# A change to a kernel

A Trainium2 kernel in raw Bass. Each change is traced through the code before it is run; then its result is given, and at the end why.

## The inputs

The reference program's inputs, by name, type and shape:

~~~text
L0_attn_h_t: float32 [8, 1024, 256]
L0_attn_W_DQ: float32 [256, 32]
L0_attn_b_DQ: float32 [32]
L0_attn_W_UQ: float32 [32, 1024]
L0_attn_b_UQ: float32 [1024]
L0_attn_W_DKV: float32 [256, 32]
L0_attn_b_DKV: float32 [32]
L0_attn_W_UK: float32 [32, 1024]
L0_attn_b_UK: float32 [1024]
L0_attn_W_UV: float32 [32, 1024]
L0_attn_b_UV: float32 [1024]
L0_attn_W_QR: float32 [32, 256]
L0_attn_b_QR: float32 [256]
L0_attn_W_KR: float32 [256, 32]
L0_attn_b_KR: float32 [32]
L0_attn_W_O: float32 [1024, 256]
L0_attn_b_O: float32 [256]
L0_ffn_g_info: float32 [12, 2, 256]
L0_ffn_W_qkv: float32 [256, 768]
L0_ffn_W_proj: float32 [256, 256]
L0_ffn_b_proj: float32 [256]
~~~

## The kernel

This version passes the check below. Parts that the changes do not touch are left out, as marked.

~~~python
import concourse.bass as bass
from concourse import mybir
from contextlib import ExitStack
F32 = mybir.dt.float32
F32R = mybir.dt.float32r
ALU = mybir.AluOpType
ACT = mybir.ActivationFunctionType
AX = mybir.AxisListType
B, S, D = 8, 1024, 256
HA, CA, DK = 8, 32, 128
HB, DB, REG = 16, 16, 5
P = 128
NC = S // P
HALF = S // 2
KD = D // P
QA_, QB_ = HA // 4, HB // 4
GA, GB = 2 * QA_, 2 * QB_
GROUPS = GA + GB
BIG = float(2.0 ** 60)
SCALE_A = float((DK + CA) ** -0.5)
SCALE_B = float(DB ** -0.5)
EPS = 1e-5
PART_K, PART_Q = (0, 0, 1), (0, 1, 0)
A_DIMS = 3 * CA
A_MAX_ROWS = A_DIMS + 2
A_ROWS = A_MAX_ROWS + 2 * HA
B_DIMS = 3 * DB
B_MAX_ROWS = B_DIMS + 2
B_ROWS = B_MAX_ROWS + 2
STEPS_A, STEPS_B = GA * NC, GB * NC
STEPS = STEPS_A + STEPS_B
PARTS = 4
STORES = ("cq", "qk0", "kt0", "kb", "qk1", "kt1", "qk2", "qk3")
RING = 4
# ... lines 35 to 41 stand in the diff
def max_units(kind, g):
    return [("m" + kind, g, a, c, kh, e) for c in range(4) for a in range(2) for kh in range(2) for e in range(2)]
def heads_of(kind, g):
    return (g // 2, g % 2) if kind == "a" else (g % QB_, g // QB_)
def pass_batch(b):
    more = b + 1 < B
    q = [("q", b, c) for c in range(NC)]
    s = [("x", b + 2)] if b + 2 < B else []
    s += [("lat", b, 0), ("lat", b, 1)] + ([("ln", b + 1)] if more else []) + (q[:2] if more else q)
    s += [("root", b + 1)] if more else [("cosroot", 6)]
    s += [("qk0", b, 0), ("qk0", b, 1), ("cq", b)]
    s += [("inv", b + 1)] if more else []
    s += [("first",)] if b == 1 else []
    s += [("cosroot", b - 2)] if b in (2, 4, 6) else []
    s += [("kt0", b, 0), ("kt0", b, 1)] + (q[2:4] if more else []) + [("kb", b, 0), ("kb", b, 1)]
    s += [("va", b), ("qk1", b, 0), ("qk1", b, 1)]
    s += [("v", b, c) for c in range(4)]
    s += [] if more else [("draw",)]
    s += [("kt1", b, 0), ("kt1", b, 1)] + (q[4:6] if more else [])
    s += [("t", b + 1, 0)] if more else []
    s += [("qk2", b, 0), ("qk2", b, 1)] + [("v", b, c) for c in range(4, NC)]
    s += [("t", b + 1, 1)] + q[6:] if more else [("mt", 0), ("mt", 1)]
    s += [("qk3", b, 0), ("qk3", b, 1)]
    lo = {2: 0, 4: 2, 6: 4, 7: 6}.get(b)
    if lo is not None:
        at = s.index(("kt0", b, 0) if more else ("qk0", b, 0))
        for part in range(COS_PARTS):
            s.insert(at + 1 + 2 * part, ("cos", lo, part))
    return s
def pass_jobs():
    extra = []
    for g in range(GA):
        units = max_units("a", g)
        extra += units[:2] + ([("fa", "a", g - 1)] if g else []) + units[2:]
    pairs = [extra[i:i + 2] for i in range(0, len(extra), 2)]
    out = [("t", 0, 0), ("t", 0, 1)]
    for b in range(B):
        jobs = pass_batch(b)
        if b >= 2:
            n = len(pairs) // (B - 2)
            mine = pairs[(b - 2) * n:(b - 1) * n] if b + 1 < B else pairs[(b - 2) * n:]
            if b + 1 == B:
                jobs.insert(len(jobs) - 4, ("fa", "a", GA - 1))
            for i in reversed(range(len(mine))):
                at = 3 + i * (len(jobs) - (4 if b + 1 < B else 10)) // len(mine)
# ... lines 87 to 153 stand in the diff
        of = 2 if len(slots) == STEPS_B and RV_AT <= k < RV_AT + NC // 2 else 3
        out += [(j, of) for part in step for j in part if j[0] != "rv" or j[1] == 0]
    return out
def index(jobs, used=(0, 0, 0, 0)):
    used, at, turn = list(used), {}, 0
    for j, of in jobs:
        bank = 2 if j[0] == "rv" else turn % of
        at[j] = bank, used[bank]
        used[bank] += 1
        turn = turn if j[0] == "rv" else bank + 1
    return at, tuple(used)
def less(a, b):
    return tuple(x - y for x, y in zip(a, b))
TAIL = [("po", c) for c in range(4, NC)]
PASS = pass_jobs()
# ... lines 169 to 174 stand in the diff
LOOP = less(U_A, R0)
R1 = tuple(x + (B - 1) * y for x, y in zip(R0, LOOP))
AT_LAST, U_LAST = index(banks(JOBS_LAST), R1)
AT_TAIL, _ = index([(j, 3) for j in TAIL], U_LAST)
class Spot:
    def __init__(self, at, b=None):
        (self.bank, self.fixed), self.b = at, b
    def before(self):
        return self.fixed if self.b is None else self.b * LOOP[self.bank] + self.fixed
    def upto(self):
        return self.fixed + 1 if self.b is None else self.b * LOOP[self.bank] + (self.fixed + 1)
def pass_spot(job):
    return Spot(AT_PASS[job])
def a_spot(n, b, job):
    return Spot(AT_A0[job]) if b is None else Spot(AT_A[job], b)
def b_spot(b, last, job):
    return Spot(AT_LAST[job]) if last else Spot(AT_B[job], b)
def dn_spot(n, i):
    if i + 1 < QUADS:
        return a_spot(n, n - 1 if n else None, ("dn", i))
    return b_spot(n, n + 1 == B, ("dn", i))
def tail_spot(job):
    return Spot(AT_TAIL[job])
class Tally:
# ... lines 199 to 209 left out
def program(nc, ctx, io, out):
# ... lines 211 to 217 left out
        return nc.dram_tensor(name, shape, F32, kind="Internal").ap()
# ... lines 219 to 235 left out
    KA = sb("KA", [P, HA, S], F32R)
    QA = sb("QA", [P, S], F32R)
# ... lines 238 to 243 left out
    XR = sb("XR", [P, NC // 2, D])
    OA = sb("OA", [P, QA_, S])
    OB = sb("OB", [P, PACK, S])
    OS = sb("OS", [P, HALF])
# ... lines 248 to 303 left out
    n2, dots, root, newton = [take(NH) for _ in range(4)]
# ... lines 305 to 339 left out
    st_out = [sem(f"st_out{i}") for i in range(RING)]
    va_out = [sem(f"va_out{i}") for i in range(2)]
    vb_out = sem("vb_out")
# ... lines 343 to 356 left out
    e_done = sem("e_done")
# ... lines 358 to 371 left out
    sha_in = sem("sha_in")
    shb_in = sem("shb_in")
# ... lines 374 to 387 left out
    NUSE = len(STORES) // RING
    LD_C, LD_A, LD_B, LD_Z = 4 * 16, 3 * 16, 16 * 16, 6 * 16
    def wait_apart(eng, what, count):
        eng.wait_ge(what, count)
        eng.sem_inc(passed, 1)
# ... lines 393 to 397 left out
    def ring_of(b, name):
        f = STORES.index(name)
        return f % RING, 16 * (NUSE * b + f // RING)
    block = ctx.enter_context(nc.Block())
    @block.sync
    def _(sp):
# ... lines 404 to 429 left out
        for h in range(HA):
            row = A_MAX_ROWS + 8 * (h // 4) + h % 4
            for w in range(2):
                sp.dma_start(KA[row + 4 * w:row + 4 * w + 1, h, :].bitcast(F32), one_row[0:1, :]).then_inc(sel_in, 16)
# ... lines 434 to 437 left out
        def store(b, name):
# ... lines 439 to 442 left out
            sp.dma_start(dst.rearrange("t p s -> p t s"), ring[buf][0:store_rows(name)]).then_inc(st_out[buf], 16)
        def stored(b, name):
            buf, base = ring_of(b, name)
            wait_apart(sp, st_out[buf], base + 16)
        def load_c(n):
            for i, part in enumerate(PART_Q):
                sp.dma_start(QA[CA * i:CA * i + CA].bitcast(F32), cq_d[n, part]).then_inc(ld_c, 16)
        def load_kb(n):
            sp.dma_start(KA[A_DIMS:A_MAX_ROWS].bitcast(F32), kb_d[n]).then_inc(ld_c, 16)
        def load_va(n):
            sp.dma_start(VA[:, :, :], va_d[n].rearrange("p (c i) -> p c i", c=NC)).then_inc(ld_va, 16)
        def load_vb(n):
            sp.dma_start(VB[:, :, :, :].rearrange("p c h d -> p (c h d)"), vb_d[n]).then_inc(ld_vb, 16)
        def load_a(n, q):
            for i, part in enumerate(PART_K):
                sp.dma_start(KA[CA * i:CA * i + CA, 4 * q:4 * q + 4].bitcast(F32),
                             kt_d[n, q, part].rearrange("(h i) s -> i h s", i=CA)).then_inc(ld_a[q], 16)
        def load_b(n, q):
            for side, dst, parts in ((0, QB, PART_Q), (1, KB, PART_K)):
                for e in range(2):
                    for i, part in enumerate(parts):
                        src = qk_d[n, q, part, 64 * side:64 * side + 64].rearrange("(a e d) s -> e d a s", a=2, e=2)
                        rows = slice(64 * e + DB * i, 64 * e + DB * i + DB)
                        sp.dma_start(dst[rows, 2 * q:2 * q + 2].bitcast(F32), src[e]).then_inc(ld_b[q], 16)
                    src = mask_rows[1 - side, :, n, :].unsqueeze(1).to_broadcast([2, 2, S])
                    rows = slice(64 * e + B_DIMS, 64 * e + B_MAX_ROWS)
                    sp.dma_start(dst[rows, 2 * q:2 * q + 2].bitcast(F32), src).then_inc(ld_b[q], 16)
        def shift(n, kind, g, spot):
            at = n * GROUPS + (g if kind == "a" else GA + g)
            slot = g % 2
            q, hf = heads_of(kind, g)
            cols = slice(hf * HALF, (hf + 1) * HALF)
# ... lines 475 to 480 stand in the diff
                             sh_d[slot].rearrange("w (h c) i -> (w h) (c i)", h=4)).then_inc(sha_in, 16)
            else:
                src = sh_d[slot].rearrange("w (e a c) i -> e w a (c i)", e=2, a=2)
                for e in range(2):
                    rows = slice(64 * e + B_MAX_ROWS, 64 * e + B_ROWS)
                    sp.dma_start(QB[rows, 2 * q:2 * q + 2, cols].bitcast(F32), src[e]).then_inc(shb_in, 16)
        def dens(n, kind, g):
            at = n * GROUPS + (g if kind == "a" else GA + g)
            slot = g % 2
            q, hf = heads_of(kind, g)
            cols = slice(hf * HALF, (hf + 1) * HALF)
            if kind == "a":
                for i in (2 * g, 2 * g + 1):
                    spot = dn_spot(n, i)
                    wait_apart(sp, m_free[spot.bank], spot.upto())
                sp.dma_start(den_d[slot].rearrange("w h s -> h w s"), DEN[0:P:32, :, :]).then_inc(den_out, 16)
                wait_apart(sp, den_out, at * 16 + 16)
                sp.dma_start(RC[:, slot, :, :], den_d[slot].rearrange("w h (r c) -> (h r) w c", c=16)
                             ).then_inc(rc_in, 16)
            else:
                wait_apart(sp, o_free, at + 1)
                src = OS[0:P:32, :] if q % 2 else OB[DB:P:32, q // 2, cols]
                sp.dma_start(den_d[slot, 0], src).then_inc(den_out, 16)
                wait_apart(sp, den_out, at * 16 + 16)
                sp.dma_start(RC[:, slot, 0, :], den_d[slot, 0].rearrange("h (r c) -> (h r) c", c=16)
                             ).then_inc(rc_in, 16)
        def recs(n, kind, g):
            at = n * GROUPS + (g if kind == "a" else GA + g)
            slot = g % 2
            wait_apart(sp, rc_done, at + 1)
            to = rec_d[slot] if kind == "a" else recb_d[slot, :, slot, :]
            sp.dma_start(to.rearrange("h (r c) -> h r c", c=16), RC[:, slot, 0, :]).then_inc(rec_out, 16)
            wait_apart(sp, rec_out, at * 16 + 16)
            if at >= 2:
                wait_apart(sp, o_done, at - 1)
            if kind == "a":
                src = rec_d[slot].unsqueeze(1).to_broadcast([4, 32, HALF])
            else:
                src = recb_d[slot].rearrange("h w s -> (h w) s").unsqueeze(1).to_broadcast([8, 16, HALF])
            sp.dma_start(RB[:, slot, :], src).then_inc(rb_in[slot], 16)
        def load_residual(b, f):
            wait_apart(sp, out_done, PRIMED + b * 32 + f * 16)
            sp.dma_start(XR[:, :, :], io["x"][b, f * HALF:(f + 1) * HALF, :].rearrange("(c p) d -> p c d", p=P)
                         ).then_inc(xr_in, 16)
# ... lines 525 to 529 left out
        def freed(b, q):
            wait_apart(sp, e_done, b * (2 * STEPS) + 2 * (STEPS_A + NC * (QB_ + q + 1)))
        def load_z(b):
# ... lines 533 to 535 left out
            for e in range(2):
# ... lines 537 to 540 left out
                for w in range(2):
                    to, of = lo + B_DIMS + w, lo + B_DIMS + 1 - w
                    sp.dma_start(dst[to:to + 1], src[of:of + 1]).then_inc(z_in, 16)
        def passing(j):
# ... lines 545 to 548 left out
            elif kind == "first":
                wait_apart(sp, sel_in, 2 * HA * 16)
                wait_apart(sp, zeros_in, 2 * 16)
                wait_apart(sp, ones_out, 16)
                for name in ("cq", "kt0", "kb", "kt1"):
                    stored(0, name)
                load_c(0)
                load_a(0, 0)
                load_kb(0)
                load_a(0, 1)
                wait_apart(sp, va_out[0], 16)
                load_va(0)
            elif kind == "cq":
                wait_apart(sp, cq_split, j[1] + 1)
                store(j[1], kind)
            elif kind in STORES and j[2] == 1:
                spot = pass_spot(j)
                wait_apart(sp, m_free[spot.bank], spot.upto())
                store(j[1], kind)
            elif kind == "va":
                b, spot = j[1], pass_spot(j)
                wait_apart(sp, m_free[spot.bank], spot.upto())
                sp.dma_start(va_d[b], VAs[:, b % 2, :]).then_inc(va_out[b % 2], 16)
            elif kind == "v" and j[2] == NC - 1:
                spot = pass_spot(j)
# ... lines 574 to 581 stand in the diff
            passing(j)
        def masks_out():
            for f in range(2):
                spot = pass_spot(("mt", f))
                wait_apart(sp, m_free[spot.bank], spot.upto())
            for s in range(2):
                sp.dma_start(mask_d[s], mask_f[:, s, :]).then_inc(mask_out, 16)
            wait_apart(sp, mask_out, 32)
            for e in range(2):
                sp.dma_start(KB[64 * e + B_MAX_ROWS:64 * e + 64, :, :].bitcast(F32),
# ... lines 592 to 665 stand in the diff
            a_steps(b + 1, b, True)
        b_steps(B - 1, True)
        dens(B - 1, "b", GB - 1)
        recs(B - 1, "b", GB - 1)
        store_out(B - 1, 1, [tail_spot(("po", c)) for c in range(4, NC)])
        wait_apart(sp, out_done, PRIMED + B * 32)
    @block.gpsimd
    def _(pool):
        nc.gpsimd.memset(ident[:, :], 0.0).then_inc(ident_in, 1)
        pool.wait_ge(ident_in, 1)
        nc.gpsimd.affine_select(out=ident[:, :], in_=ident[:, :], compare_op=ALU.not_equal, fill=1.0, base=0,
                                pattern=[[-1, P]], channel_multiplier=1).then_inc(const_ready, 1)
        fills = [(one_row[:, :], 1.0), (zero[:, :], 0.0), (KA[96:P].bitcast(F32), 0.0), (latT[96:97, :], 1.0),
                 (ones32[:, :], 1.0), (VB[:, :, :, :], 1.0), (QA[96:P, :].bitcast(F32), 1.0)]
        pool.wait_ge(const_ready, 1)
        for i, (where, value) in enumerate(fills):
            nc.gpsimd.memset(where, value).then_inc(filled, 1)
            pool.wait_ge(filled, i + 1)
        def normalise(b):
            i = b % 2
            pool.wait_ge(inv_done, b + 1)
            if b >= 2:
                pool.wait_ge(t_done, 2 * (b - 2) + 2)
            for f in range(2):
# ... lines 690 to 693 left out
        def split_cq(b):
# ... lines 695 to 698 left out
            if base:
                pool.wait_ge(st_out[buf], base)
# ... lines 701 to 713 left out
        def add_four(n, i, t):
# ... lines 715 to 722 left out
            wait_apart(pool, e_done, n * (2 * STEPS) + (2 * k + 2))
            nc.gpsimd.tensor_tensor(four, probs(k - 1) if t == 1 else four, probs(k), ALU.add).then_inc(summed, 1)
        def residual(b, f):
            part = XR[:, :, :]
            wait_apart(pool, xr_in, b * 32 + f * 16 + 16)
            nc.gpsimd.tensor_tensor(part, part, cst[:, :].unsqueeze(1).to_broadcast([P, 4, D]), ALU.add
                                    ).then_inc(xr_ready, 1)
        def scale(n, kind, g):
            at = n * GROUPS + (g if kind == "a" else GA + g)
# ... lines 732 to 734 left out
            wait_apart(pool, rb_in[slot], n * (GROUPS * 8) + ((g if kind == "a" else GA + g) // 2 * 16 + 16))
            wait_apart(pool, o_free, at + 1)
            if kind == "b" and q % 2:
                part, dst = OS[:, :], OB[:, q // 2, cols]
                nc.gpsimd.tensor_tensor(part, part, RB[:, slot, :], ALU.mult).then_inc(scaled, 1)
                wait_apart(pool, scaled, n * 4 + (g // 2 + 1))
                wait_apart(pool, o_done, n * GROUPS + (GA + g))
                nc.gpsimd.tensor_tensor(dst, dst, part, ALU.add).then_inc(o_done, 1)
# ... lines 743 to 745 left out
        def a_steps(n, b, before):
            for i in range(QUADS):
                add_four(n, i, 1)
                if i % 2 == 0:
                    if i >= 4:
                        scale(n, "a", i // 2 - 2)
                    elif before:
                        scale(b, "b", GB - 2 + i // 2)
                add_four(n, i, 2)
                add_four(n, i, 3)
                if not before and i == 3:
                    pool.wait_ge(st_out[3], NUSE * B * 16)
                    nc.gpsimd.memset(Z[:, :].bitcast(F32), 0.0).then_inc(z_clear, 1)
        def b_steps(b, last):
            n = b + 1
            residual(b, 0)
            for g in range(GB):
                if g < 2:
                    scale(b, "a", GA - 2 + g)
# ... lines 765 to 772 left out
        scale(B - 1, "b", GB - 2)
        scale(B - 1, "b", GB - 1)
    @block.scalar
    def _(act):
        def passing(j):
            kind = j[0]
            if kind == "t":
                _, b, f = j
# ... lines 781 to 790 left out
            elif kind == "q":
                _, b, c = j
# ... lines 793 to 800 left out
            elif kind in STORES and kind != "cq":
                _, b, hf = j
                spot, rows = pass_spot(j), store_rows(kind)
                buf, base = ring_of(b, kind)
                if hf == 0 and base:
                    act.wait_ge(st_out[buf], base)
# ... lines 807 to 809 left out
            elif kind == "v":
                _, b, c = j
# ... lines 812 to 814 left out
                elif c == 0:
                    act.wait_ge(vb_out, b * 16)
# ... lines 817 to 819 left out
            elif kind == "va":
                b, spot = j[1], pass_spot(j)
                if b >= 2:
                    act.wait_ge(va_out[b % 2], b // 2 * 16)
# ... lines 824 to 832 left out
        def exps(n, k, kind):
            step = n * STEPS + k
            if step >= 4:
                act.wait_ge(pv_done, step - 3)
                if 4 <= k < STEPS_A + 4:
                    j = k - 4
                    act.wait_ge(summed, n * (3 * QUADS) + (3 * (j // 4) + max(0, j % 4 - 1) + 1))
            for pair in range(2):
                act.wait_ge(s_full, n * (2 * STEPS) + (2 * k + pair + 1))
                nc.scalar.activation(probs(k)[:, 2 * pair:2 * pair + 2, :],
                                     Sg[pair][:, :].rearrange("p (j s) -> p j s", j=2), ACT.Exp,
                                     scale=SCALE_A if kind == "a" else SCALE_B).then_inc(e_done, 1)
        def take_out(n, kind, g):
            at = GA + g if kind == "b" else g
            q, hf = heads_of(kind, g)
            cols = slice(hf * HALF, (hf + 1) * HALF)
            act.wait_ge(pv_done, n * STEPS + NC * (at + 1))
            if kind == "a":
                nc.scalar.activation(OA[:, q, cols], O[:, :], ACT.Copy).then_inc(o_free, 1)
            elif q % 2:
                if g > 1:
                    act.wait_ge(o_done, n * GROUPS + (at - 1))
# ... lines 855 to 857 left out
        def take_dens(n, i):
            spot, at = dn_spot(n, i), n * GROUPS + i // 2
            if i % 2 == 0 and (n or i):
                last = at - 1 if i else (n - 1) * GROUPS + (GA - 1)
# ... lines 862 to 864 left out
        def a_steps(n, b, before):
            for k in range(STEPS_A):
                exps(n, k, "a")
                if k == 0 and before:
                    take_out(b, "b", GB - 1)
# ... lines 870 to 873 left out
        def b_steps(b, last):
            for k in range(STEPS_B):
                exps(b, STEPS_A + k, "b")
                if k == 0:
                    take_out(b, "a", GA - 1)
# ... lines 879 to 882 left out
                if k in (RS_AT, RS_AT + 1):
                    hf, spot = k - RS_AT, b_spot(b, last, ("rs", k - RS_AT))
# ... lines 885 to 887 left out
                if k == RT_AT - 2:
# ... lines 889 to 891 left out
                if k in (RT_AT, RT_AT + 1):
                    hf, spot = k - RT_AT, b_spot(b, last, ("rt", k - RT_AT))
# ... lines 894 to 901 left out
        take_out(B - 1, "b", GB - 1)
    @block.tensor
    def _(pe):
        mm = nc.tensor.matmul
        def passing(j):
            kind = j[0]
            if kind == "t":
                _, b, f = j
# ... lines 910 to 921 left out
            if kind in ("ma", "fa", "mt"):
                job(j, spot, 0, None)
                return
            if spot.fixed:
                pe.wait_ge(m_free[spot.bank], spot.before())
            m, b = M4[spot.bank], j[1]
            if kind in ("lat", "qk0", "qk1", "qk2", "qk3"):
# ... lines 929 to 936 left out
                for k in range(KD):
                    done = mm(m[0:rows, :], w[:, k, :], xnT[b % 2][:, k, hf * HALF:(hf + 1) * HALF],
                              start=(k == 0), stop=(k == KD - 1))
            elif kind in ("kt0", "kt1", "kb"):
# ... lines 941 to 944 left out
                done = mm(m[0:store_rows(kind), :], lhs, latT[0:97, hf * HALF:(hf + 1) * HALF], start=True, stop=True)
# ... lines 946 to 949 left out
            elif kind == "q":
                for k in range(KD):
                    done = mm(m[:, 0:D + HB], xnT[b % 2][:, k, j[2] * P:(j[2] + 1) * P], wq_x[:, k, :],
                              start=(k == 0), stop=(k == KD - 1))
            elif kind == "v":
                for k in range(KD):
                    done = mm(m[:, 0:D], xnT[b % 2][:, k, j[2] * P:(j[2] + 1) * P], Wqkv[:, k, 2 * D:3 * D],
                              start=(k == 0), stop=(k == KD - 1))
            done.then_inc(m_full[spot.bank], 1)
        def job(j, spot, n, b, last_batch=False):
# ... lines 960 to 962 left out
            elif not (spot.b is None and spot.fixed == 0):
                pe.wait_ge(m_free[spot.bank], spot.before())
            m = M4[spot.bank]
            if kind in ("ma", "mb"):
                _, g, a, c, kh, e = j
# ... lines 968 to 971 left out
                if kind == "ma":
# ... lines 973 to 975 left out
                    done = mm(m[:, :], QA[0:A_MAX_ROWS, at:at + P], KA[0:A_MAX_ROWS, 4 * q + 2 * a + e, keys],
                              start=True, stop=True)
                else:
# ... lines 979 to 981 left out
                    done = mm(m[:, :], QB[rows, 2 * q + a, at:at + P], KB[rows, 2 * q + a, keys],
                              start=True, stop=True)
            elif kind == "fa":
                pe.wait_ge(nm_ready, n * GROUPS + ((j[2] if j[1] == "a" else GA + j[2]) + 1))
# ... lines 986 to 990 left out
            elif kind == "rs":
                if j[1] == 0:
                    pe.wait_ge(z_in, n * LD_Z + LD_Z)
                for i in range(2 * QB_):
                    done = mm(m[:, :], Z[:, 144 * i - 16 * i:144 * i - 16 * i + P],
# ... lines 996 to 1002 left out
            elif kind == "rv":
                c = j[1]
                rt = b_spot(n, last_batch, ("rt", c // 4))
                pe.wait_ge(m_free[rt.bank], rt.upto())
                for q in range(QB_):
                    for jj in range(4):
                        h = 4 * q + jj
                        done = mm(m[32 * jj:32 * jj + 32, 8 * q:8 * q + 8], of_v(c, h),
                                  PRT[:, c, 8 * h:8 * h + 8], start=(c == 0 and q == 0), stop=(c == NC - 1),
                                  skip_group_check=True)
                if c + 1 < NC:
                    return
            elif kind == "dn":
                i = j[1]
                pe.wait_ge(summed, n * (3 * QUADS) + (3 * i + 3))
                for jj in range(4):
                    done = mm(m[32 * jj:32 * jj + 32, :], ones32[:, :], SUM[:, i % 2, jj, :], start=True, stop=True,
                              skip_group_check=True)
            elif kind == "po":
                if j[1] == 0:
                    pe.wait_ge(reg_fix, n + 1)
                if j[1] == NC // 2:
                    pe.wait_ge(o_done, n * GROUPS + GROUPS)
                at = j[1] * P
                for q in range(QA_):
                    mm(m[:, 0:D], OA[:, q, at:at + P], NA[:, q, :], start=(q == 0), stop=False)
# ... lines 1029 to 1035 stand in the diff
            step = k if kind == "a" else STEPS_A + k
            if c == 0 and pair == 0:
                if kind == "a":
                    pe.wait_ge(sha_in, max(GA, n * GA + (g + 1)) * 16)
                else:
# ... lines 1041 to 1047 stand in the diff
                else:
                    rows = slice(64 * e, 64 * e + B_ROWS)
                    last = mm(to, KB[rows, 2 * q + pair, ks], QB[rows, 2 * q + pair, qs], start=True, stop=True)
            last.then_inc(s_full, 1)
        def values(n, k, kind):
            g, c = k // NC, k % NC
            q, _ = heads_of(kind, g)
            step = k if kind == "a" else STEPS_A + k
            if c == 0 and not (n == 0 and step == 0):
                pe.wait_ge(o_free, n * GROUPS + step // NC)
            elif c == 0:
                pe.wait_ge(m_free[3], U_PASS[3])
            if step == 0:
                pe.wait_ge(ld_va, n * 16 + 16)
            elif step == STEPS_A:
                pe.wait_ge(ld_vb, n * 16 + 16)
            pe.wait_ge(e_done, n * (2 * STEPS) + (2 * step + 2))
            for jj in range(4):
                lhs = VA[:, c, :] if kind == "a" else of_v(c, 4 * q + jj)
                last = mm(O[32 * jj:32 * jj + 32, :], lhs, probs(step)[:, jj, :], start=(c == 0), stop=(c == NC - 1),
                          skip_group_check=True)
            last.then_inc(pv_done, 1)
        def of_batch(j, n, b):
            own = j[0] in ("mb", "dn", "rs", "rt", "rv", "po") or (j[0] == "fa" and j[1] == "b")
            return b if own else n
        pe.wait_ge(const_ready, 1)
        for j in PASS[:2]:
# ... lines 1075 to 1077 left out
        for h in range(HA):
            g = Sg[0][0:97, 64 * h:64 * h + 33]
            mm(g, Lp[:, h, :], Rp[:, h, :], start=True, stop=False)
            last = mm(g, sel[0:CA, :], KRp[0:CA, h, :], start=False, stop=True)
        last.then_inc(setup_pe, 1)
        for h in range(HA):
            j, q = h % 4, h // 4
            last = mm(M[1 + q][32 * j:32 * j + 32, 0:D], Wuv[:, h, :], Wo[:, h, :], start=True, stop=True)
        last.then_inc(setup_pe, 1)
        pe.wait_ge(setup_dve, 1)
        for h in range(HA):
            last = mm(M[0][:, 0:D], buvb[:, h, :], Wo[:, h, :], start=(h == 0), stop=(h == HA - 1))
        last.then_inc(setup_pe, 1)
        pe.wait_ge(setup_dve, 2)
        for j in PASS[2:]:
            passing(j)
        def a_steps(n, b, before):
            slots = JOBS_A if before else JOBS_A0
            def some(k, part):
                for j in slots[k][part]:
                    job(j, a_spot(n, b, j), b if j[0] == "po" else n, b)
            for k in range(STEPS_A):
                some(k, 0)
                scores(n, k, "a", 0)
                some(k, 1)
                scores(n, k, "a", 1)
                some(k, 2)
                if k:
                    values(n, k - 1, "a")
                elif before:
                    values(b, STEPS_B - 1, "b")
                some(k, 3)
        def b_steps(b, last):
            n = b + 1
            slots = JOBS_LAST if last else JOBS_B
            def some(k, part):
                for j in slots[k][part]:
                    at = ("rv", 0) if j[0] == "rv" else j
# ... lines 1116 to 1124 stand in the diff
                else:
                    values(b, STEPS_A - 1, "a")
                some(k, 3)
        a_steps(0, None, False)
        for b in range(B - 1):
            b_steps(b, False)
            a_steps(b + 1, b, True)
        b_steps(B - 1, True)
        values(B - 1, STEPS_B - 1, "b")
        for j in TAIL:
            job(j, tail_spot(j), B - 1, B - 1, True)
    @block.vector
    def _(dve):
        v = nc.vector
        own = Tally(dve, chain)
        def inverse(y, x, t, ready=None):
            for link in (lambda: v.reciprocal(y, y),
                         lambda: v.tensor_tensor(t, y, y, ALU.mult),
                         lambda: v.tensor_tensor(t, t, x, ALU.mult),
                         lambda: v.tensor_scalar(t, t, -0.5, 1.5, ALU.mult, ALU.add)):
                own.link(link())
                own.settle()
            last = v.tensor_tensor(y, y, t, ALU.mult)
            if ready is None:
                own.link(last)
# ... lines 1150 to 1206 left out
        def cosines(lo, part):
# ... lines 1208 to 1210 left out
            if part == 0:
# ... lines 1212 to 1214 left out
            if part == 0:
                own.link(v.reciprocal(y[:, 0:half], y[:, 0:half]))
            elif part == 1:
                own.link(v.reciprocal(y[:, half:2 * half], y[:, half:2 * half]))
            elif part == 2:
                own.link(v.tensor_tensor(t, y, y, ALU.mult))
            elif part == 3:
                own.link(v.tensor_tensor(t, t, x, ALU.mult))
            elif part == 4:
                own.link(v.tensor_scalar(t, t, -0.5, 1.5, ALU.mult, ALU.add))
            elif part == 5:
                own.link(v.tensor_tensor(y, y, t, ALU.mult))
            elif part == 6:
# ... lines 1228 to 1259 left out
        def passing(j):
# ... lines 1261 to 1271 left out
            elif kind in ("ma", "fa", "mt"):
                job(j, pass_spot(j), 0, None)
            elif kind == "lat":
                _, b, hf = j
# ... lines 1276 to 1283 left out
            elif kind in STORES and kind != "cq":
                _, b, hf = j
# ... lines 1286 to 1292 left out
            elif kind == "q" and j[2] % 4 == 3:
                _, b, c = j
# ... lines 1295 to 1298 left out
        def job(j, spot, n, b):
# ... lines 1300 to 1304 left out
            if kind in ("ma", "mb"):
                _, g, a, c, kh, e = j
                unit = 8 * a + 4 * e + c if kind == "ma" else 8 * e + 4 * a + c
# ... lines 1308 to 1311 left out
            elif kind == "fa":
                at = j[2] if j[1] == "a" else GA + j[2]
                if not (n == 0 and at == 0):
                    dve.wait_ge(sh_out, n * (GROUPS * 16) + at * 16)
# ... lines 1316 to 1327 left out
        def invert(n, kind, g):
            at = n * GROUPS + (g if kind == "a" else GA + g)
# ... lines 1330 to 1335 left out
        def peak(b, last):
            rs = b_spot(b, last, ("rs", 1))
# ... lines 1338 to 1341 left out
        def registers(b, last, part):
            if part == 0:
                rv = b_spot(b, last, ("rv", 0))
# ... lines 1345 to 1347 left out
            elif part == 1:
                own.settle()
                own.link(v.reciprocal(rt1[:, :, :, :], rt1[:, :, :, :]))
            elif part == 2:
# ... lines 1352 to 1358 left out
        def fix(b):
            wait_apart(dve, or_ready, b + 1)
            wait_apart(dve, o_done, b * GROUPS + (GA + QB_))
# ... lines 1362 to 1365 left out
        def a_steps(n, b, before):
            slots = JOBS_A if before else JOBS_A0
            for k in range(STEPS_A):
                for j in (j for part in slots[k] for j in part):
                    job(j, a_spot(n, b, j), b if j[0] == "po" else n, b)
                if k == 5 and before:
                    invert(b, "b", GB - 1)
                if k >= 15 and k % NC == 7:
                    invert(n, "a", k // NC - 1)
        def b_steps(b, last):
            n = b + 1
            slots = JOBS_LAST if last else JOBS_B
            for k in range(STEPS_B):
                if k == 44:
                    fix(b)
                for j in (j for part in slots[k] for j in part):
                    own_batch = j[0] in ("mb", "dn", "rs", "rt", "rv", "po") or (j[0] == "fa" and j[1] == "b")
                    job(j, b_spot(b, last, ("rv", 0) if j[0] == "rv" else j), b if own_batch else n, b)
                if k == RS_AT + 3:
                    peak(b, last)
                if 0 <= k - RX_AT < 4:
                    registers(b, last, k - RX_AT)
                if k == 7:
                    invert(b, "a", GA - 1)
# ... lines 1390 to 1392 left out
        n0, per = own.n, GROUPS + 1 + 5 + GA
        for b in range(B - 1):
# ... lines 1395 to 1397 left out
            assert own.n == per, (own.n, per)
        own.base, own.n = (B - 1) * per + n0, 0
        b_steps(B - 1, True)
        invert(B - 1, "b", GB - 1)
# ... lines 1402 to 1408 left out
    at = {k[len("L0_attn_"):]: v for k, v in a.items() if k.startswith("L0_attn_")}
# ... lines 1410 to 1450 left out
~~~

## The check

Each version is built for the chip and then run in the instruction-level simulator with its race detector on. The run must end, and the outputs must be finite and agree with the reference within bounds. A version can fail by a data race, a semaphore race, a deadlock, NaN or inf, wrong values, a read of memory that it has not written, or a refusal by the build. The simulator fills memory that was never written with NaN and refuses most reads of bytes that still belong to an earlier tile.

## Change 1, to the kernel above

~~~diff
--- before.py
+++ after.py
@@ -35,7 +35,8 @@
 COS_PARTS = 8
 SILENT = ("x", "t", "ln", "root", "inv", "cq", "first", "cosroot", "cos", "draw")
 PRIMED = 1
-RS_AT, RT_AT, RV_AT, RX_AT = 3, 9, 12, 17
+RS_AT, RT_AT, RV_AT, RX_AT = 5, 11, 14, 19
+PO_B, PO_A = (45, 47, 53, 55), (13, 14, 15, 16)
 QUADS = STEPS_A // 4
 PACK = QB_ // 2
 ROOT_OPS = 5
@@ -87,67 +88,71 @@
                 jobs[at:at] = mine[i]
         out += jobs
     return out
-def place(s, at, kind, nxt):
-    units = max_units(kind, nxt)
-    for i in range(NC):
-        step, (u0, u1, u2, u3) = s[at + i], units[4 * i:4 * i + 4]
-        if len(s) == STEPS_B and at + i < 2:
-            step[1] += [u0]
-            step[2] = [u1] + step[2]
-            step[3] += [u2, u3]
-        elif len(s) == STEPS_B and kind == "a":
-            step[0] += [u0, u1]
-            step[2] = [u2, u3] + step[2]
-        elif len(s) == STEPS_B:
-            step[0] += [u0, u1]
-            step[1] += [u2]
-            step[2] = [u3] + step[2]
-        elif kind == "a":
-            step[1] += [u0]
-            step[2] = [u1] + step[2] + [u2]
-            step[3] += [u3]
-        else:
-            step[2] += [u0, u1]
-            step[3] += [u2, u3]
+def unit_slots():
+    few = {RS_AT, RS_AT + 1, RT_AT, RT_AT + 1, *range(RV_AT, RV_AT + NC // 2), *PO_B}
+    counts_a = [4 if k in PO_A else 5 for k in range(STEPS_A)]
+    rest = (GROUPS * 4 * NC - sum(counts_a) - 3 * len(few), STEPS_B - len(few))
+    counts_b, i = [], 0
+    for k in range(STEPS_B):
+        counts_b.append(3 if k in few else (i + 1) * rest[0] // rest[1] - i * rest[0] // rest[1])
+        i += k not in few
+    order = [("a", 2), ("a", 3)] + [("b", g) for g in range(GB)] + [("a", 0), ("a", 1)]
+    stream = [u for kind, g in order for u in max_units(kind, g)]
+    units, ends, at = [], [[] for _ in range(STEPS)], 0
+    for k, n in enumerate(counts_a + counts_b):
+        units.append(stream[at:at + n])
+        for i in range(at, at + n):
+            if i % (4 * NC) == 4 * NC - 1:
+                kind, g = order[i // (4 * NC)]
+                ends[(k + 1) % STEPS].append(("fa", kind, g))
+        at += n
+    assert at == len(stream)
+    return units, ends
+UNITS, FA = unit_slots()
+def lay(step, units, fa, sizes, behind):
+    i, n = sizes[0], sizes[0] + sizes[1]
+    step[0] += units[:i]
+    step[1] += units[i:n]
+    step[2] = fa + (units[n:] + step[2] if behind else step[2] + units[n:])
 def jobs_b(more):
     s = [[[] for _ in range(PARTS)] for _ in range(STEPS_B)]
-    for g in range(GB):
-        if g + 1 < GB:
-            s[g * NC + 1][2].append(("fa", "b", g + 1))
-        elif more:
-            s[g * NC + 1][2].append(("fa", "a", 0))
     s[3][3].append(("dn", QUADS - 1))
     for hf in range(2):
         s[RS_AT + hf][2].append(("rs", hf))
         s[RT_AT + hf][2].append(("rt", hf))
     for c in range(NC):
         s[RV_AT + c // 2][2].append(("rv", c))
-    for c, at in enumerate((45, 47, 53, 55)):
+    for c, at in enumerate(PO_B):
         s[at][2].append(("po", c))
-    for g in range(GB):
-        if g + 2 < GB:
-            place(s, g * NC, "b", g + 2)
-        elif more:
-            place(s, g * NC, "a", g + 2 - GB)
+    for k in range(STEPS_B):
+        units = [u for u in UNITS[STEPS_A + k] if more or u[0] == "mb"]
+        fa = [j for j in FA[STEPS_A + k] if more or j[1] == "b"]
+        registers = RV_AT <= k < RV_AT + NC // 2
+        sizes = (2, 0) if registers or (units and units[0][0] == "ma") else (2, 1)
+        lay(s[k], units, fa, sizes, registers)
     return s
 def jobs_a(first):
     s = [[[] for _ in range(PARTS)] for _ in range(STEPS_A)]
-    for g in range(GA):
-        if g + 1 == GA:
-            s[g * NC + 1][2].append(("fa", "b", 0))
-        elif not first:
-            s[g * NC + 1][2].append(("fa", "a", g + 1))
     for i in range(QUADS - 1):
         s[4 * i + 7][3].append(("dn", i))
     if not first:
-        for c, at in enumerate((13, 14, 15, 16)):
+        for c, at in enumerate(PO_A):
             s[at][2].append(("po", 4 + c))
-    for g in range(GA):
-        if g + 2 >= GA:
-            place(s, g * NC, "b", g + 2 - GA)
-        elif not first:
-            place(s, g * NC, "a", g + 2)
+    for k in range(STEPS_A):
+        units = [u for u in UNITS[k] if not first or u[0] == "mb"]
+        fa = [j for j in FA[k] if not first or j[1] == "b"]
+        sizes = (2, 1) if units and units[0][0] == "ma" else (2, 0) if k in PO_A else (3, 0)
+        lay(s[k], units, fa, sizes, False)
     return s
+def halves_order(slots):
+    out = []
+    for step in slots:
+        pair, last = [], 1
+        for part in step[0:2]:
+            last = part[-1][5] if part and part[-1][0] == "mb" else last
+            pair.append((1 - last, last))
+        out.append(pair)
+    return out
 def banks(slots):
     out = []
     for k, step in enumerate(slots):
@@ -169,6 +174,7 @@
 AT_PASS, U_PASS = index([(j, 4) for j in PASS if j[0] not in SILENT])
 JOBS_A0, JOBS_A = jobs_a(True), jobs_a(False)
 JOBS_B, JOBS_LAST = jobs_b(True), jobs_b(False)
+ORDER_B, ORDER_LAST = halves_order(JOBS_B), halves_order(JOBS_LAST)
 AT_A0, R0 = index(banks(JOBS_A0), U_PASS)
 AT_B, U_B = index(banks(JOBS_B), R0)
 AT_A, U_A = index(banks(JOBS_A), U_B)
@@ -475,6 +481,10 @@
             wait_apart(sp, m_free[spot.bank], spot.upto())
             sp.dma_start(sh_d[slot].rearrange("w p i -> p w i"), sh[:, :, :]).then_inc(sh_out, 16)
             wait_apart(sp, sh_out, at * 16 + 16)
+            if kind == "a" and n * GA + g:
+                wait_apart(sp, sha_in, (n * GA + g) * 16)
+            elif kind == "b" and n * GB + g:
+                wait_apart(sp, shb_in, (n * GB + g) * 32)
             if kind == "a":
                 row = A_MAX_ROWS + 8 * q
                 sp.dma_start(QA[row:row + 8, cols].bitcast(F32),
@@ -574,8 +584,6 @@
                 wait_apart(sp, m_free[spot.bank], spot.upto())
                 sp.dma_start(vb_d[j[1]], VB[:, :, :, :].rearrange("p c h d -> p (c h d)")).then_inc(vb_out, 16)
             elif kind == "fa":
-                if j[2]:
-                    wait_apart(sp, sha_in, j[2] * 16)
                 shift(0, "a", j[2], pass_spot(j))
         prime(sp, out_done)
         for j in PASS:
@@ -592,74 +600,80 @@
                              ones_d.unsqueeze(1).to_broadcast([64 - B_MAX_ROWS, 2 * QB_, S])).then_inc(ones_in, 16)
             wait_apart(sp, ones_in, 32)
         def a_steps(n, b, before):
-            for g in range(GA):
-                if not before and g == 0:
-                    for i in range(2):
-                        wait_apart(sp, va_out[i], B // 2 * 16)
-                    masks_out()
-                    load_b(0, 0)
-                    wait_apart(sp, vb_out, B * 16)
-                    load_vb(0)
-                kind, nxt = ("a", g + 1) if g + 1 < GA else ("b", 0)
-                if before or kind == "b":
-                    shift(n, kind, nxt, a_spot(n, b, ("fa", kind, nxt)))
-                if g:
-                    dens(n, "a", g - 1)
-                elif before:
-                    dens(b, "b", GB - 1)
-                if before:
-                    if g == 0:
+            for k in range(STEPS_A):
+                for _, kind, g in FA[k]:
+                    if before or kind == "b":
+                        shift(n, kind, g, a_spot(n, b, ("fa", kind, g)))
+                if not before:
+                    if k == 0:
+                        for i in range(2):
+                            wait_apart(sp, va_out[i], B // 2 * 16)
+                        masks_out()
+                        load_b(0, 0)
+                        wait_apart(sp, vb_out, B * 16)
+                        load_vb(0)
+                    if k == 8:
+                        load_b(0, 1)
+                        for i in range(RING):
+                            wait_apart(sp, st_out[i], NUSE * B * 16)
+                    if k == 16:
+                        load_b(0, 2)
+                    if k == 24:
+                        load_b(0, 3)
+                else:
+                    if k == 1:
+                        dens(b, "b", GB - 1)
+                    if k == 5:
+                        recs(b, "b", GB - 1)
+                    if k == 7:
                         freed(b, 3)
                         load_b(n, 3)
+                    if k == 16:
                         wait_apart(sp, pv_done, b * STEPS + STEPS)
                         load_vb(n)
-                    if g == 2:
+                    if k == 18:
                         store_out(b, 1, [a_spot(n, b, ("po", c)) for c in range(4, NC)])
-                if g == 3:
+                if k == 25:
                     load_z(n)
-                if g:
-                    recs(n, "a", g - 1)
-                elif before:
-                    recs(b, "b", GB - 1)
-                if not before and g == 1:
-                    load_b(0, 1)
-                if not before and g == 2:
-                    for i in range(RING):
-                        wait_apart(sp, st_out[i], NUSE * B * 16)
-                    load_b(0, 2)
-                    load_b(0, 3)
+                if k >= NC and k % NC == 4:
+                    dens(n, "a", k // NC - 1)
+                if k >= NC and k % NC == 7:
+                    recs(n, "a", k // NC - 1)
         def b_steps(b, last):
             n = b + 1
-            for g in range(GB):
-                if g + 1 < GB:
-                    shift(b, "b", g + 1, b_spot(b, last, ("fa", "b", g + 1)))
-                elif not last:
-                    shift(n, "a", 0, b_spot(b, last, ("fa", "a", 0)))
-                if g:
-                    dens(b, "b", g - 1)
-                else:
+            for k in range(STEPS_B):
+                for _, kind, g in FA[STEPS_A + k]:
+                    if kind == "b":
+                        shift(b, "b", g, b_spot(b, last, ("fa", "b", g)))
+                    elif not last:
+                        shift(n, "a", g, b_spot(b, last, ("fa", "a", g)))
+                if k >= NC and k % NC == 1:
+                    dens(b, "b", k // NC - 1)
+                if k == 2:
+                    load_residual(b, 0)
+                if k == 4:
                     dens(b, "a", GA - 1)
-                if g == 0:
-                    load_residual(b, 0)
+                if k == 7:
+                    recs(b, "a", GA - 1)
                 if not last:
-                    if g == 1:
+                    if k == 10:
                         wait_apart(sp, pv_done, b * STEPS + STEPS_A)
                         load_c(n)
-                        load_a(n, 0)
                         load_kb(n)
                         load_va(n)
-                    if g == 2:
+                    if k == 16:
+                        load_a(n, 0)
+                    if k == 24:
                         load_a(n, 1)
-                    if g > 4:
-                        freed(b, g - 5)
-                        load_b(n, g - 5)
-                if g == 7:
+                    if k > 5 * NC and k % NC == 2:
+                        freed(b, k // NC - 5)
+                        load_b(n, k // NC - 5)
+                if k == 57:
                     store_out(b, 0, [b_spot(b, last, ("po", c)) for c in range(4)])
+                if k == 59:
                     load_residual(b, 1)
-                if g:
-                    recs(b, "b", g - 1)
-                else:
-                    recs(b, "a", GA - 1)
+                if k >= NC and k % NC == 5:
+                    recs(b, "b", k // NC - 1)
         a_steps(0, None, False)
         for b in range(B - 1):
             b_steps(b, False)
@@ -1029,7 +1043,7 @@
                 for q in range(PACK):
                     done = mm(m[:, 0:D], OB[:, q, at:at + P], Wp[:, q, :], start=False, stop=(q == PACK - 1))
             done.then_inc(m_full[spot.bank], 1)
-        def scores(n, k, kind, pair):
+        def scores(n, k, kind, pair, order=(0, 1)):
             g, c = k // NC, k % NC
             q, hf = heads_of(kind, g)
             qs, ks = slice(hf * HALF, (hf + 1) * HALF), slice(c * P, (c + 1) * P)
@@ -1041,7 +1055,7 @@
                     pe.wait_ge(shb_in, n * (GB * 32) + (g + 1) * 32)
             if not (n == 0 and step == 0):
                 pe.wait_ge(e_done, n * (2 * STEPS) + (2 * step + pair - 1))
-            for e in ((0, 1) if kind == "a" or pair == 0 else (1, 0)):
+            for e in order:
                 to = Sg[pair][:, e * HALF:(e + 1) * HALF]
                 if kind == "a":
                     last = mm(to, KA[0:A_ROWS, 4 * q + 2 * pair + e, ks], QA[0:A_ROWS, qs], start=True, stop=True)
@@ -1116,9 +1130,9 @@
                     job(j, b_spot(b, last, at), of_batch(j, n, b), b, last)
             for k in range(STEPS_B):
                 some(k, 0)
-                scores(b, k, "b", 0)
+                scores(b, k, "b", 0, (ORDER_LAST if last else ORDER_B)[k][0])
                 some(k, 1)
-                scores(b, k, "b", 1)
+                scores(b, k, "b", 1, (ORDER_LAST if last else ORDER_B)[k][1])
                 some(k, 2)
                 if k:
                     values(b, k - 1, "b")
~~~

### Trace

1. The hunks, in order.
 - Constants: RS_AT, RT_AT, RV_AT, RX_AT become 5, 11, 14, 19; PO_B and PO_A are new.
 - Job layout: `place` goes. `unit_slots`, `lay`, `UNITS` and `FA` spread the `ma`/`mb` units (M banks) and place `fa` where a group's units end. `halves_order` is new.
 - `ORDER_B` and `ORDER_LAST` are built.
 - `shift`: waits on `sha_in` or `shb_in` are added before the DMA into QA or QB; the `sha_in` wait in `passing` is dropped.
 - SP `a_steps` and `b_steps`: everything is keyed by step k instead of group g (KA, QA, QB, KB, VA, VB, XR loads; dens, recs, stores).
 - `scores`: the order of the two e halves becomes an argument, passed in the B steps.

2. Unit counts. HA=8 gives QA_=2 and GA=4; QB_=4 and GB=8; GROUPS=12; NC=8; STEPS_A=32, STEPS_B=64, STEPS=96. The stream holds 12*32 = 384 units. `counts_a` is 28*5+4*4 = 156. `few` = {5,6,11,12,14,15,16,17,45,47,53,55}, 12 steps, so 36 units. `rest` is (192, 52), and the 52 other steps telescope to 192. 156+36+192 = 384, so `assert at == len(stream)` holds.

3. Where `fa` falls. The order is a2, a3, b0..b7, a0, a1.
 - a2 ends at index 31. Step 6 holds 30..34, so `FA[7]` gets a2.
 - a3 ends at 63. Step 12 holds 60..64, so `FA[13]` gets a3.
 - b0 ends at 95. Steps 13 to 16 hold 65..80 and step 19 holds 91..95, so `FA[20]`.
 - b1 ends at 127, in step 26 (126..130), so `FA[27]`.
 - b2 ends at 159. B step 0 holds 156..158 and B step 1 holds 159..162, so `FA[34]`, B step 2.
 - a1 ends at 383, in the last B step, and `(k + 1) % STEPS` gives `FA[0]`, the first A step of the next batch.
 Scores of a1, a2, a3, b0, b1, b2 start at A 8, 16, 24 and B 0, 8, 16. Each `fa` precedes its use.

4. Is the shift counter still ordered? The new wait before writing group (n, g) of kind a is `(n * GA + g) * 16`. For n=1, g=2 it asks 96, and six earlier A shifts give 6*16. For b, each shift makes two increments of 16 and the wait asks 32 per earlier shift. PE waits for `max(GA, n * GA + (g + 1)) * 16`, met only after group g's own DMA. The dropped wait of `passing` is carried by the new line in `shift`. This closes.

5. Does a shift write QA while scores read it? The shift writes `QA[row:row + 8, cols]` with `row = A_MAX_ROWS + 8 * q`. A_MAX_ROWS is 98 and A_ROWS is 98+16 = 114, so q=0 owns rows 98..105 and q=1 owns rows 106..113. Scores read `QA[0:A_ROWS, qs]`: all 114 rows of one column half, whatever q is. `heads_of("a", g)` gives g0=(0, half 0), g1=(0, half 1), g2=(1, half 0), g3=(1, half 1). A shift therefore needs no running group on its column half. Before the change, group g+1's shift ran during group g, whose half is the other one.

6. Group by group after the change.
 - a1 at A step 0 writes half 1 while group 0 reads half 0. No overlap.
 - a2 at A step 7 writes half 0. Group 0 also reads half 0, but `fa` lies in `step[2]`, and `some(k, 2)` follows `scores(n, k, "a", 1)`. Step 7 is group 0's last, so no half-0 read follows until step 16, which waits on `sha_in`. The Trainium skill's TensorE page says matmuls complete in program order, so `fa` finishing implies the step 7 scores finished, and SP waits through `m_free[spot.bank]`. This closes.
 - a3 at A step 13 writes rows 106..113 of columns 512..1023. Group 1 runs in steps 8..15 and reads rows 0..113 of those columns. PE still issues scores 14 and 15 after the step 13 `fa`, so eight matmuls read bytes the shift DMA writes.

7. Does anything hold the a3 DMA until scores 15 are done? The SP chain for n=1 at k=13 is `wait_apart(sp, m_free[spot.bank], spot.upto())`, the DMA to `sh_d`, `wait_apart(sp, sh_out, at * 16 + 16)`, then `wait_apart(sp, sha_in, (n * GA + g) * 16)`, which is 7*16 = 112. The first shows the step 13 `fa` was consumed. The second shows the DRAM write landed. The third shows older shifts landed. None depends on `s_full`, `e_done` or `pv_done` of steps 14 and 15. Earlier SP work in the loop does not either: `dens(n, "a", 0)` at k=12 waits for `dn` 0 and 1 (steps 7 and 11), and `store_out` comes only at k=18.

8. Does PE wait in the other direction? Scores wait on `sha_in` only when `c == 0 and pair == 0`, for group 1 at step 8 with (4+2)*16 = 96. Steps 14 and 15 have c=6 and c=7 and wait only on `e_done`. The a3 increment to 128 is required first at step 24. Thus the reads and the DMA are unordered both ways. Zero selectors in KA for the other q may hide a value change, but the bytes are still read while written.

9. Does the first batch escape? In `a_steps(0, None, False)` a-kind shifts are skipped because they ran in `passing`. The first exposed A phase is n=1, and the pattern recurs for n=2..7.

10. The B side: `QB[rows, 2 * q:2 * q + 2, cols]` is written per q, and scores read `QB[rows, 2 * q + pair, qs]`. b2 is written at B step 2 while b0 (q=0) runs, so the slices are disjoint. b4 shares q=0 with b0, but in the other column half. This closes.

11. Loads. `load_a(n, 0)` at B 16 and `load_a(n, 1)` at B 24 follow `pv_done` of STEPS_A, waited at B 10. The first `ma` a0 unit is index 320, offset 164 of B's 228, well after. `freed` at B 42, 50, 58 waits for groups 4, 5, 6, the last users of q 0, 1, 2, and A 7 does q=3. `mb` units of b4 (offsets 36..67) are behind long before B 42. No fault appears.

12. Registers: `rv` runs at B 14..17 on bank 2 while other jobs rotate over two banks, by `RV_AT <= k < RV_AT + NC // 2`. `registers` starts at 19 and `fix` at 44 precedes the first `po` at 45. `halves_order` only reorders two matmuls with separate 512-column halves; `last.then_inc` stays on the later one. The omitted maxima buffers cannot be judged here.

13. Hang check: the printed SP waits follow their producers. `recs` at A 5 needs DVE's `invert` at A 5; `dens` of a3 at B 4 follows `dn` 7 at B 3; `recs` at B 7 meets `invert` at B 7. No cycle is visible.

14. Forecast: the run should get through the first A and B phases, then meet the a3 shift of n=1, whose DMA into QA rows 106..113, columns 512..1023, is unordered with the group 1 scores at steps 14 and 15. This is structural, independent of timing, and should be reported as a data race. Wrong values would be secondary.

Verdict before the run: it fails with a data race (chance of passing: 6 in 100).

### Result

The version failed with a data race.

~~~text
RaceCondition: Single-core race (core 0)
READ(QA) without proper synchronization with prior op WRITE(QA) that updates sha_in to 128, but this READ only waited on sha_in >= 96. The prior op is SDMA packets on HWDGE queue of SP (qSPDynamicHW) engines 0,1,2,3,4,5,6,7 (#384 on engine 0).
Prior Instruction I-903 :  SP DMACopy out=[dt.float32@QA_set+109056:[[1024, 8], [1, 512]]] in=[dt.float32@sh_d_set+4096:[[512, 8], [1, 512]]] queue=qSPDynamicHW mode=Copy oob_is_err=True cce_op=AluOpType.bypass single_packet=False ant_dge_precooked=True  update:S[sha_in]+=16
Current Instruction I-14345 :  PE Matmult wait:S[e_done]>=219 out=[dt.float32@S0_set:[[1024, 128], [1, 512]]] in=[dt.float32r@QA_set+512:[[1024, 114], [1, 512]], dt.float32r@KA_set+768:[[8192, 114], [1, 128]]] start_tensor_calc=True stop_tensor_calc=True tile_size=(128, 128) tile_position=(0, 0) 
~~~

## Trying a fix

Steps 6 to 8 of the trace found this: 109056 is 106 * 1024 + 512, the a3 shift of n=1 that brings `sha_in` to 128; `e_done` 219 is step 14, pair 0, whose group waited for 96. The early `FA[13]` exposed it; `shift` must wait for group `g - 2`.

~~~diff
--- before.py
+++ after.py
@@ -482,4 +482,6 @@
             sp.dma_start(sh_d[slot].rearrange("w p i -> p w i"), sh[:, :, :]).then_inc(sh_out, 16)
             wait_apart(sp, sh_out, at * 16 + 16)
+            if kind == "a" and n and g >= 2:
+                wait_apart(sp, e_done, n * (2 * STEPS) + 2 * NC * (g - 1))
             if kind == "a" and n * GA + g:
                 wait_apart(sp, sha_in, (n * GA + g) * 16)
~~~

For a3 the count is 192n + 32, reached after the exponentials of step 15, hence after the last read of that half. The first batch is exempt, since its shifts precede all scores. The new risk is a hang, but `dens` at 12 and `sh_out` come before the wait, and nothing printed up to step 15 needs later SP work. A second fault in the moved loads or left-out maxima code remains possible. Chance of passing: 80 in 100.

The patched version passed the check.

The run confirms that the added `e_done` wait closes the reported race and that the run ends; it was not run on a chip. The patch cures the fault, giving up the overlap of a3's QA load with steps 13 to 15. For g=2 it orders more than needed: `fa` at step 7 already follows the last scores of group 0. In the try, "the last read of that half" is group 1's last read: group 3 reads the half again from step 24. If "must wait" means an added wait, it is too strong: a3's `fa` at step 16 would also do, by queue order (not run).

## Why change 1 failed

The deciding rule is the message's: a read overlapping a DMA write must be ordered after that write, as by a wait for its increment, unless the DMA itself is held until after the read. Before the change, a3's `fa` stood at A step 17, behind the last scores of group 1 at step 15; queue order on PE and the `m_free` wait of SP then held the DMA.

On a chip harm is unlikely (not run): the printed KA fills and selector writes leave rows 106..113 zero for heads 0 to 3, so finite old or new QA bytes add nothing.

The trace in hindsight. The forecast was right, and steps 6 to 8 decided it. The unit count, `FA[13]`, the waits of 96 and 112 and the eight exposed matmuls hold when recounted. The result settles the doubt of step 8: the checker counts overlapping bytes even under zero selectors. Step 12 left the omitted maxima buffers unjudged; the patched version passed without any change to them.

To carry over. When a refill is moved earlier in a schedule, compare the full row and column range that the running group's matmuls read, zero-weighted rows included, with the range the refill writes, and find what orders the DMA after the last such read.
